# A change to a kernel

A Trainium2 kernel in Tile for eight cores. Each change is traced through the code before it is run; then its result is given, and at the end why.

## The inputs

From the reference program:

~~~python
kernel_name = 'mk_seq_preln_d1_jaxref_r8_7dae99'
_drawn_inputs = setup_float32
def setup_float32(seed: int=0):
    np.random.seed(seed)
    _w = jnp.asarray
    def _L0_attn_setup():
        import jax, jax.numpy as jnp
        import numpy as np
        import math
        DIM_EMB = 128
        DIM_QK = 128
        DIM_V = 128
        NORM_FACT = 1.0 / math.sqrt(DIM_EMB)
        key = jax.random.key(0)
        k0, k1, k2, k3 = jax.random.split(key, 4)
        x = jax.random.normal(k0, (4, 512, DIM_EMB), dtype=jnp.float32)
        s = 1.0 / math.sqrt(DIM_EMB)
        Wq = jax.random.uniform(k1, (DIM_QK, DIM_EMB), jnp.float32, -s, s)
        Wk = jax.random.uniform(k2, (DIM_QK, DIM_EMB), jnp.float32, -s, s)
        Wv = jax.random.uniform(k3, (DIM_V, DIM_EMB), jnp.float32, -s, s)
        return {'x': x, 'Wq': Wq, 'Wk': Wk, 'Wv': Wv}
    _L0_attn_in = _L0_attn_setup()
    def _L0_ffn_setup():
        import jax, jax.numpy as jnp
        import numpy as np
        B, S, D, E = (4, 256, 128, 8)
        H = 2 * D
        key = jax.random.key(0)
        ks = jax.random.split(key, 7)
        s_d = 1.0 / np.sqrt(D)
        s_h = 1.0 / np.sqrt(H)
        return {'x': jax.random.normal(ks[0], (B, S, D), dtype=jnp.float32), 'w_router': jax.random.normal(ks[1], (D, E), dtype=jnp.float32) * s_d, 'b_router': jnp.zeros((E,), dtype=jnp.float32), 'w1': jax.random.normal(ks[2], (E, D, H), dtype=jnp.float32) * s_d, 'b1': jnp.zeros((E, H), dtype=jnp.float32), 'w2': jax.random.normal(ks[3], (E, H, D), dtype=jnp.float32) * s_h, 'b2': jnp.zeros((E, D), dtype=jnp.float32)}
    _L0_ffn_in = _L0_ffn_setup()
    _d = {'L0_attn_x': _L0_attn_in['x'], 'L0_attn_Wq': _L0_attn_in['Wq'], 'L0_attn_Wk': _L0_attn_in['Wk'], 'L0_attn_Wv': _L0_attn_in['Wv'], 'L0_ffn_w_router': _L0_ffn_in['w_router'], 'L0_ffn_b_router': _L0_ffn_in['b_router'], 'L0_ffn_w1': _L0_ffn_in['w1'], 'L0_ffn_b1': _L0_ffn_in['b1'], 'L0_ffn_w2': _L0_ffn_in['w2'], 'L0_ffn_b2': _L0_ffn_in['b2']}
    _x0 = _d['L0_attn_x']
    _d['L0_attn_x'] = jax.random.normal(jax.random.fold_in(jax.random.key(0), 1), (4, 1024, 128), dtype=_x0.dtype)
    del _x0
    return _d
def setup_float32(seed=0):
    import zlib
    import numpy as np
    out = dict(_drawn_inputs(seed))
    spreads = {'L0_ffn_b_router': (0.0, 0.1), 'L0_ffn_b1': (0.0, 0.305), 'L0_ffn_b2': (0.0, 0.1)}
    factors = {}
    for name, (base, spread) in spreads.items():
        noise = np.random.default_rng([zlib.crc32(name.encode()), seed]).standard_normal(out[name].shape)
        drawn = base * np.exp(spread * noise) if base else spread * noise
        out[name] = jnp.asarray(drawn.astype(out[name].dtype))
    for name, factor in factors.items():
        out[name] = (out[name] * factor).astype(out[name].dtype)
    return out
def setup_inputs():
    return {k: jnp.asarray(v).astype(jnp.bfloat16) for k, v in setup_float32(0).items()}
~~~

## The kernel

This version passes the check below.

~~~python
import math
import concourse.bass as bass
from concourse import mybir
from concourse.kernels.custom_comms.operand import get_peer_info
from concourse.libnrt import PhysicalAddress, logical_to_physical_core_id
BF = mybir.dt.bfloat16
F32 = mybir.dt.float32
ACTF = mybir.ActivationFunctionType
ALU = mybir.AluOpType
AX = mybir.AxisListType
EPS = 1e-5
BIG = 1e30
I32 = mybir.dt.int32
PM = (5, 2)
NP = max(PM)
LO = min(PM)
ON_DVE = {(0, 5), (0, 6), (1, 4), (1, 5)}
ENG = (mybir.EngineType.PE, mybir.EngineType.Activation, mybir.EngineType.DVE)
ORDERED = {*ENG, mybir.EngineType.Pool}
NORM2 = 43.0
ON_POOL = {(0, 7), (1, 6), (1, 7)}
R128 = math.sqrt(128.0)
def input_shard_spec():
    return {"L0_attn_x": (("core_a", "core_b"), None, None)}
def kernel(tc, ins, outs):
    nc = tc.nc
    out = outs[0]
    x = ins["L0_attn_x"]
    with (
        tc.sbuf_pool(name="const", bufs=1) as cp,
        tc.sbuf_pool(name="work", bufs=1) as wp,
        tc.psum_pool(name="ps", bufs=1) as pp,
    ):
        def acc(name, dt=F32):
            return pp.tile([128, 512 if dt == F32 else 1024], dt, name=name, tag="acc", bufs=8)
        x_sb = wp.tile([128, 8, 128], BF, name="x_sb")
        xv = x[0].rearrange("(h g p j) d -> h p g (j d)", h=2, g=2, p=128, j=2)
        for h in range(2):
            nc.sync.dma_start(
                out=x_sb[:, 4 * h : 4 * h + 4, :].rearrange("p (g j) d -> p g (j d)", g=2), in_=xv[h])
        nc.scalar.preload_act_table_set("natural_log_exp_and_others")
        wq = cp.tile([128, 128], BF, name="wq")
        wk = cp.tile([128, 128], BF, name="wk")
        wv = cp.tile([128, 128], BF, name="wv")
        nc.scalar.dma_start(out=wq[:], in_=ins["L0_attn_Wq"][:, :])
        nc.scalar.dma_start(out=wk[:], in_=ins["L0_attn_Wk"][:, :])
        nc.scalar.dma_start(out=wv[:], in_=ins["L0_attn_Wv"][:, :])
        w1 = cp.tile([128, 8, 256], BF, name="w1")
        w2 = cp.tile([128, 8, 2, 128], BF, name="w2")
        wr = cp.tile([128, 8], BF, name="wr")
        nc.sync.dma_start(out=w2[:], in_=ins["L0_ffn_w2"].rearrange("e (p c) d -> p e c d", c=2))
        nc.sync.dma_start(out=w1[:], in_=ins["L0_ffn_w1"].rearrange("e d h -> d e h"))
        nc.sync.dma_start(out=wr[:], in_=ins["L0_ffn_w_router"][:, :])
        zz = cp.tile([128, 512], BF, name="zz")
        nc.vector.memset(zz[:], 0.0)
        ones = cp.tile([128, 128], BF, name="ones")
        nc.vector.memset(ones[:], 1.0)
        epsc = cp.tile([128, 1], F32, name="epsc")
        nc.gpsimd.memset(epsc[:], EPS)
        ident = cp.tile([128, 128], BF, name="ident")
        nc.gpsimd.memset(ident[:], 0.0)
        nc.gpsimd.affine_select(
            out=ident[:], in_=ident[:], compare_op=ALU.not_equal, fill=1.0, base=0,
            pattern=[[-1, 128]], channel_multiplier=1,
        )
        def warm(n, name):
            d_ps = acc(name)
            for _ in range(n):
                nc.tensor.matmul(d_ps[:, 0:512], lhsT=zz[:, 0:128], rhs=zz[:], start=True, stop=True)
        b1n = cp.tile([8, 256], BF, name="b1n")
        nc.gpsimd.dma_start(out=b1n[:], in_=ins["L0_ffn_b1"][:, :])
        b2p = cp.tile([128, 128], BF, name="b2p")
        nc.gpsimd.memset(b2p[:], 0.0)
        nc.gpsimd.dma_start(out=b2p[0:8, :], in_=ins["L0_ffn_b2"][:, :])
        brp = cp.tile([128, 8], BF, name="brp")
        nc.gpsimd.memset(brp[:], 0.0)
        nc.gpsimd.dma_start(out=brp[0:1, :], in_=ins["L0_ffn_b_router"][:].unsqueeze(0))
        xown = wp.tile([128, 4, 128], BF, name="xown")
        rev = cp.tile([128, 2, 8], F32, name="rev")
        pv = cp.tile([128, 1], F32, name="pv")
        eye = cp.tile([8, 8], F32, name="eye")
        neg = cp.tile([8, 8], F32, name="neg")
        pen = cp.tile([128, NP, 2, 128], BF, name="pen")
        every = [wp.tile([128, 7, 256], BF, name=f"every{g}") for g in range(2)]
        b1t = cp.tile([128, 2, 8], F32, name="b1t")
        tab = [cp.tile([128, 128], BF, name=f"tab{q}") for q in range(2)]
        tf = [cp.tile([40, 128], F32, name=f"tf{q}") for q in range(2)]
        sel = cp.tile([8, 40], BF, name="sel")
        noth = cp.tile([128, 8, 8], BF, name="noth")
        rb1 = cp.tile([128, 8, 2], BF, name="rb1")
        radj = cp.tile([128, 8 - LO, 2, 40], BF, name="radj")
        for z in (radj, pen, *tab):
            zf = z[:].bitcast(F32)
            nc.vector.memset(zf, 0.0)
        def constants():
            nc.gpsimd.iota(rev[:], pattern=[[0, 2], [-1, 8]], base=8, channel_multiplier=0,
                           allow_small_or_imprecise_dtypes=True)
            nc.gpsimd.memset(pv[:], -1.0)
            for r0 in (0, 32):
                nc.gpsimd.iota(pv[r0 : r0 + 8, :], pattern=[[0, 1]], base=8, channel_multiplier=-1,
                               allow_small_or_imprecise_dtypes=True)
            nc.gpsimd.memset(sel[:], 0.0)
            for r0 in (0, 32):
                nc.gpsimd.tensor_copy(sel[:, r0 : r0 + 8], ident[0:8, 0:8])
            nc.gpsimd.memset(noth[:], -1.0)
            nc.gpsimd.affine_select(out=noth[:], in_=noth[:], compare_op=ALU.not_equal, fill=0.0, base=0,
                                    pattern=[[1, 8], [-1, 8]], channel_multiplier=0)
        def bias_columns():
            b1_ps = acc("b1_ps", BF)
            for c in range(2):
                nc.tensor.transpose(
                    b1_ps[:, c * 8 : c * 8 + 8],
                    b1n[:].rearrange("e (p c) -> e c p", c=2)[:, c, :],
                    ident[0:8, 0:8],
                )
            return b1_ps
        def bias_rest(b1_ps):
            nc.vector.tensor_copy(b1t[:], b1_ps[:, 0:16].rearrange("p (c e) -> p c e", c=2))
            nc.gpsimd.tensor_scalar(out=rb1[:].rearrange("p e c -> p c e"), in0=b1t[:], scalar1=0.0, scalar2=None,
                                    op0=ALU.max)
            for r0 in (0, 32):
                nc.gpsimd.tensor_tensor(
                    out=radj[:, :, :, r0 : r0 + 8],
                    in0=rb1[:, LO:8, :].unsqueeze(3).to_broadcast([128, 8 - LO, 2, 8]),
                    in1=noth[:, LO:8, :].unsqueeze(2).to_broadcast([128, 8 - LO, 2, 8]), op=ALU.mult)
            nc.gpsimd.tensor_copy(eye[:], ident[0:8, 0:8])
            nc.gpsimd.tensor_scalar(out=neg[:], in0=eye[:], scalar1=-1.0, scalar2=BIG, op0=ALU.add, op1=ALU.mult)
            for e in range(NP):
                nc.gpsimd.tensor_scalar(
                    out=pen[0:8, e, :, :], in0=b1n[:].rearrange("e (p c) -> e c p", c=2),
                    scalar1=eye[:, e : e + 1], scalar2=neg[:, e : e + 1], op0=ALU.mult, op1=ALU.add)
        def bias_table(q):
            t_ps = acc(f"t_ps{q}")
            if q == 0:
                nc.tensor.matmul(t_ps[0:40, 0:128], lhsT=sel[:], rhs=b2p[0:8, :], start=True, stop=False)
            es = range(PM[0], 8) if q == 0 else range(PM[1], PM[0])
            for i, (e, c) in enumerate((e, c) for e in es for c in range(2)):
                nc.tensor.matmul(t_ps[0:40, 0:128], lhsT=radj[:, e - LO, c, :], rhs=w2[:, e, c, :],
                                 start=(q == 1 and i == 0), stop=(e == es[-1] and c == 1))
            nc.scalar.copy(tf[q][:], t_ps[0:40, 0:128])
        def split_table(q):
            if q == 1:
                nc.gpsimd.tensor_tensor(out=tf[1][:], in0=tf[1][:], in1=tf[0][:], op=ALU.add)
            nc.gpsimd.tensor_copy(tab[q][0:40, :], tf[q][:])
            nc.gpsimd.tensor_tensor(out=tab[q][32:40, :], in0=tf[q][32:40, :], in1=tab[q][32:40, :], op=ALU.subtract)
        st = wp.tile([128, 8, 3], F32, name="st")
        rs = wp.tile([128, 8], F32, name="rs")
        rl = wp.tile([128, 8], F32, name="rl")
        nm = wp.tile([128, 8], F32, name="nm")
        xh = wp.tile([128, 8, 128], BF, name="xh")
        xt = wp.tile([128, 1024], BF, name="xt")
        a_sb = cp.tile([128, 128], BF, name="a_sb")
        wvt = cp.tile([128, 128], BF, name="wvt")
        gt = wp.tile([128, 512], BF, name="gt")
        def xhat(j, eng):
            if eng is nc.scalar:
                nc.scalar.activation(xh[:, j, :], x_sb[:, j, :], ACTF.Identity,
                                     bias=nm[:, j : j + 1], scale=rs[:, j : j + 1])
            else:
                eng.tensor_scalar(
                    out=xh[:, j, :], in0=x_sb[:, j, :], scalar1=st[:, j, 1:2],
                    scalar2=rs[:, j : j + 1], op0=ALU.subtract, op1=ALU.mult)
        def neg_mean(h):
            hs = slice(4 * h, 4 * h + 4)
            nc.vector.scalar_tensor_tensor(out=nm[:, hs], in0=st[:, hs, 1], scalar=-1.0, in1=rs[:, hs],
                                           op0=ALU.mult, op1=ALU.mult)
        def front():
            half_pe = nc.tensor.partition_id() % 2
            half_g = nc.gpsimd.partition_id() % 2
            warm(6, "warm0")
            for h in range(2):
                hs = slice(4 * h, 4 * h + 4)
                for g in range(2 * h, 2 * h + 2):
                    nc.vector.bn_stats(
                        out=st[:, 2 * g : 2 * g + 2, :].rearrange("p t s -> p (t s)"),
                        in_=x_sb[:, 2 * g : 2 * g + 2, :].rearrange("p t d -> p d t"),
                    )
                nc.scalar.activation(rl[:, hs], st[:, hs, 2], ACTF.Ln, bias=epsc[:], scale=1.0 / 128.0)
                nc.scalar.activation(rs[:, hs], rl[:, hs], ACTF.Exp, scale=-0.5)
            neg_mean(0)
            for j in range(3):
                xhat(j, nc.vector)
            neg_mean(1)
            for j, eng in ((7, nc.gpsimd), (3, nc.scalar), (4, nc.vector), (5, nc.vector), (6, nc.scalar)):
                xhat(j, eng)
            nc.gpsimd.tensor_copy(xown[:], x_sb[:, bass.ds(half_g * 4, 4), :])
            constants()
            a_ps = acc("a_ps")
            nc.tensor.matmul(a_ps[:, 0:128], lhsT=wq[:], rhs=wk[:], start=True, stop=True)
            nc.scalar.copy(a_sb[:], a_ps[:, 0:128])
            xt_ps = [acc(f"xt_ps{h}", BF) for h in range(2)]
            for j in range(8):
                nc.tensor.transpose(xt_ps[j // 4][:, (j % 4) * 128 : (j % 4 + 1) * 128], xh[:, j, :], ident[:])
            wvt_ps = acc("wvt_ps", BF)
            nc.tensor.transpose(wvt_ps[:, 0:128], wv[:], ident[:])
            nc.vector.tensor_copy(xt[:, 0:512], xt_ps[0][:, 0:512])
            nc.vector.tensor_copy(xt[:, 512:1024], xt_ps[1][:, 0:512])
            b1_ps = bias_columns()
            warm(2, "warm1")
            for q, cpy in ((0, nc.scalar.copy), (1, nc.vector.tensor_copy)):
                g_ps = acc(f"g_ps{q}")
                nc.tensor.matmul(g_ps[:, 0:256], lhsT=a_sb[:], rhs=xt[:, bass.ds(half_pe * 512 + q * 256, 256)],
                                 start=True, stop=True)
                cpy(gt[:, 256 * q : 256 * q + 256], g_ps[:, 0:256])
            nc.vector.tensor_scalar(out=wvt[:], in0=wvt_ps[:, 0:128], scalar1=1.0 / R128, scalar2=None, op0=ALU.mult)
            warm(1, "warm2")
            bias_rest(b1_ps)
        va = wp.tile([128, 8, 129], BF, name="va")
        nc.gpsimd.memset(va[:, :, 128:129], 1.0)
        def values(h):
            v_ps = acc(f"v_ps{h}")
            for j in range(4):
                k = 4 * h + j
                nc.tensor.matmul(v_ps[:, j * 128 : (j + 1) * 128], lhsT=xt[:, k * 128 : (k + 1) * 128],
                                 rhs=wvt[:], start=True, stop=True)
            nc.vector.tensor_copy(va[:, 4 * h : 4 * h + 4, 0:128],
                                  v_ps[:].rearrange("p (a b) -> p a b", a=4))
        h1 = wp.tile([128, 4, 128], F32, name="h1")
        rc = wp.tile([128, 4], F32, name="rc")
        st2 = wp.tile([128, 4, 3], F32, name="st2")
        rs2 = wp.tile([128, 4], F32, name="rs2")
        rl2 = wp.tile([128, 4], F32, name="rl2")
        x2 = wp.tile([128, 4, 128], BF, name="x2")
        x2t = wp.tile([128, 512], BF, name="x2t")
        pt = wp.tile([128, 2, 8, 256], BF, name="pt")
        lmx = wp.tile([128, 4], F32, name="lmx")
        dl = wp.tile([128, 4, 8], F32, name="dl")
        sl = wp.tile([128, 4, 8], F32, name="sl")
        ixc = wp.tile([128, 4], BF, name="ixc")
        ex = wp.tile([128, 4, 8], F32, name="ex")
        pr = wp.tile([128, 4], F32, name="pr")
        prs = wp.tile([128, 4], F32, name="prs")
        oht = wp.tile([128, 512], BF, name="oht")
        ixp = {}
        x2m = wp.tile([128, 2, 8, 256], BF, name="x2m")
        hm = wp.tile([128, 2, 8, 2, 256], BF, name="hm")
        fin = [wp.tile([128, 256], BF, name=f"fin{g}") for g in range(2)]
        dg = wp.tile([128, 4, 128], BF, name="dg")
        mx = wp.tile([128, 4, 2], F32, name="mx")
        def true_max():
            for t in range(4):
                for kk in range(2):
                    l_ps = acc(f"l_ps{t}{kk}")
                    nc.tensor.matmul(l_ps[:], lhsT=gt[:, t * 128 : (t + 1) * 128],
                                     rhs=xt[:, kk * 512 : kk * 512 + 512], start=True, stop=True)
                    nc.vector.tensor_reduce(out=mx[:, t, kk : kk + 1], in_=l_ps[:], axis=AX.X, op=ALU.max)
                nc.vector.tensor_tensor(out=mx[:, t, 0:1], in0=mx[:, t, 0:1], in1=mx[:, t, 1:2], op=ALU.max)
                nc.vector.tensor_scalar(out=dg[:, t, :], in0=ident[:], scalar1=mx[:, t, 0:1], scalar2=-1.0,
                                        op0=ALU.mult, op1=ALU.mult)
        def logits(q, kk):
            lt_ps = acc(f"lt_ps{q}{kk}")
            for k2 in range(2):
                k = kk * 2 + k2
                nc.tensor.matmul(lt_ps[:, k2 * 256 : (k2 + 1) * 256], lhsT=xt[:, k * 128 : (k + 1) * 128],
                                 rhs=gt[:, q * 256 : (q + 1) * 256], start=True, stop=True)
            nc.scalar.activation(pt[:, q, 2 * kk : 2 * kk + 2, :].rearrange("p a b -> p (a b)"), lt_ps[:], ACTF.Exp)
        def shifted_logits(k):
            lt_ps = acc(f"ls_ps{k}")
            nc.tensor.matmul(lt_ps[:], lhsT=ones[:], rhs=dg[:].rearrange("p a b -> p (a b)"), start=True, stop=False)
            nc.tensor.matmul(lt_ps[:], lhsT=xt[:, k * 128 : (k + 1) * 128], rhs=gt[:], start=False, stop=True)
            nc.scalar.activation(pt[:, :, k, :], lt_ps[:].rearrange("p (q n) -> p q n", q=2), ACTF.Exp)
        ops = {}
        def slot(d, key, name, again):
            if not again:
                d[key] = acc(name)
            return d[key]
        def mix(t, again, ks=range(8)):
            q, i = t // 2, t % 2
            if ks[0] == 0:
                slot(ops, t, f"o_ps{t}", again and t > 1)
            for k in ks:
                nc.tensor.matmul(ops[t][:, 0:129], lhsT=pt[:, q, k, i * 128 : (i + 1) * 128], rhs=va[:, k, :],
                                 start=(k == 0), stop=(k == 7))
        def inverse(t):
            nc.vector.reciprocal(rc[:, t : t + 1], ops[t][:, 128:129])
        def residual(t):
            nc.vector.scalar_tensor_tensor(
                out=h1[:, t, :], in0=ops[t][:, 0:128], scalar=rc[:, t : t + 1], in1=xown[:, t, :],
                op0=ALU.mult, op1=ALU.add)
        hs = wp.tile([128, 4, 128], F32, name="hs")
        def residual_split(t):
            nc.scalar.activation(hs[:, t, :], ops[t][:, 0:128], ACTF.Copy, scale=rc[:, t : t + 1])
            nc.gpsimd.tensor_tensor(out=h1[:, t, :], in0=hs[:, t, :], in1=xown[:, t, :], op=ALU.add)
        def stats2(q):
            qs = slice(2 * q, 2 * q + 2)
            nc.vector.bn_stats(
                out=st2[:, qs, :].rearrange("p t s -> p (t s)"),
                in_=h1[:, qs, :].rearrange("p t d -> p d t"),
            )
        def xhat2(q):
            x2t_ps = acc(f"x2t_ps{q}", BF)
            for t in range(2 * q, 2 * q + 2):
                nc.vector.tensor_scalar(
                    out=x2[:, t, :], in0=h1[:, t, :], scalar1=st2[:, t, 1:2],
                    scalar2=rs2[:, t : t + 1], op0=ALU.subtract, op1=ALU.mult)
                nc.tensor.transpose(x2t_ps[:, (t - 2 * q) * 128 : (t - 2 * q + 1) * 128], x2[:, t, :], ident[:])
            return x2t_ps
        def evac2(q, x2t_ps):
            nc.vector.tensor_copy(x2t[:, 256 * q : 256 * q + 256], x2t_ps[:, 0:256])
        rps = {}
        def scores(q):
            r_ps = slot(rps, q, f"r_ps{q}", False)
            for t in range(2):
                rr = r_ps[:, t * 8 : t * 8 + 8]
                nc.tensor.matmul(rr, lhsT=x2t[:, q * 256 + t * 128 : q * 256 + (t + 1) * 128], rhs=wr[:],
                                 start=True, stop=False)
                nc.tensor.matmul(rr, lhsT=ones[:], rhs=brp[:], start=False, stop=True)
        def router(q):
            qs = slice(2 * q, 2 * q + 2)
            r_ps = rps[q]
            lg = r_ps[:, 0:16].rearrange("p (a b) -> p a b", a=2)
            nc.vector.tensor_reduce(out=lmx[:, qs], in_=lg, axis=AX.X, op=ALU.max)
            for t in range(2):
                nc.vector.scalar_tensor_tensor(out=sl[:, 2 * q + t, :], in0=lg[:, t, :],
                                               scalar=lmx[:, 2 * q + t : 2 * q + t + 1], in1=rev[:, 0, :],
                                               op0=ALU.is_ge, op1=ALU.mult)
            nc.vector.tensor_reduce(out=ixc[:, qs], in_=sl[:, qs, :], axis=AX.X, op=ALU.max)
            nc.vector.tensor_tensor(out=dl[:, qs, :], in0=lg, in1=lmx[:, qs].unsqueeze(2).to_broadcast([128, 2, 8]),
                                    op=ALU.subtract)
        ixs = wp.tile([128, 2, 256], BF, name="ixs")
        def copy_index(q):
            nc.scalar.copy(ixs[:, q, :], ixp[q][:, 0:256])
        def index(q, again=False):
            ix_ps = slot(ixp, q, f"ix_ps{q}", again)
            for t in range(2):
                nc.tensor.matmul(ix_ps[:, t * 128 : (t + 1) * 128],
                                 lhsT=ixc[:, 2 * q + t : 2 * q + t + 1].to_broadcast([128, 128]), rhs=ident[:],
                                 start=True, stop=True)
        def onehot(q):
            nc.vector.tensor_scalar(out=oht[:, q * 256 : q * 256 + 256], in0=ixp[q][:, 0:256], scalar1=pv[:],
                                    scalar2=None, op0=ALU.is_equal)
        def prob(q):
            qs = slice(2 * q, 2 * q + 2)
            nc.scalar.activation(ex[:, qs, :], dl[:, qs, :], ACTF.Exp)
            nc.vector.tensor_reduce(out=prs[:, qs], in_=ex[:, qs, :], axis=AX.X, op=ALU.add)
            nc.vector.reciprocal(pr[:, qs], prs[:, qs])
        w1v = w1[:].rearrange("p e (h c) -> p e c h", c=2)
        def masked(q, e):
            if (q, e) in ON_POOL:
                m = x2m[:, q, e, :]
                nc.gpsimd.tensor_scalar(out=m, in0=ixs[:, q, :], scalar1=float(8 - e), scalar2=None, op0=ALU.is_equal)
                nc.gpsimd.tensor_tensor(out=m, in0=m, in1=x2t[:, 256 * q : 256 * q + 256], op=ALU.mult)
                return
            nc.vector.scalar_tensor_tensor(
                out=x2m[:, q, e, :], in0=ixp[q][:, 0:256], scalar=float(8 - e),
                in1=x2t[:, 256 * q : 256 * q + 256], op0=ALU.is_equal, op1=ALU.mult)
        def layer1(q, e):
            for c in range(2):
                if c == 0 or (q, e) == (1, 7):
                    hps[q, e, c] = acc(f"h_ps{q}{e}{c}")
                else:
                    hps[q, e, c] = hps[q, e, 0]
                nc.tensor.matmul(hps[q, e, c][:, c * 256 : c * 256 + 256], lhsT=w1v[:, e, c, :], rhs=x2m[:, q, e, :],
                                 start=True, stop=True)
        def relu1(q, e):
            for c in range(2):
                hc = hps[q, e, c][:, c * 256 : c * 256 + 256]
                if (q, e) in ON_DVE or (q, e, c) == (1, 7, 1):
                    nc.vector.tensor_scalar(out=hm[:, q, e, c, :], in0=hc, scalar1=b1t[:, c, e : e + 1], scalar2=0.0,
                                            op0=ALU.add, op1=ALU.max)
                else:
                    nc.scalar.activation(hm[:, q, e, c, :], hc, ACTF.Relu, bias=b1t[:, c, e : e + 1])
        hps = {}
        def open1(q, e, again=False):
            hp = slot(hps, (q, e), f"h_ps{q}{e}", again)
            for c in range(2):
                nc.tensor.matmul(hp[:, c * 256 : c * 256 + 256], lhsT=w1v[:, e, c, :],
                                 rhs=x2t[:, 256 * q : 256 * q + 256], start=(c == 0), stop=False)
        def close1(q, e):
            hp = hps[q, e]
            for c in range(2):
                nc.tensor.matmul(hp[:, c * 256 : c * 256 + 256], lhsT=pen[:, e, c, :],
                                 rhs=oht[:, 256 * q : 256 * q + 256], start=False, stop=(c == 1))
            ho = hm[:, q, e, :, :].rearrange("p c n -> p (c n)")
            if (q, e) in ON_DVE:
                nc.vector.tensor_scalar(out=ho, in0=hp[:], scalar1=0.0, scalar2=None, op0=ALU.max)
            else:
                nc.scalar.activation(ho, hp[:], ACTF.Relu)
        yp = {}
        def layer2(q, e, last=False, ts=None):
            for t in range(2) if ts is None else ts:
                if (q, t) not in yp:
                    yp[q, t] = acc(f"y_ps{q}{t}") if q or not t else yp[q, 0]
                yt = yp[q, t][:, t * 128 : t * 128 + 128]
                own = q == 1
                for c in range(2):
                    nc.tensor.matmul(yt, lhsT=hm[:, q, e, c, t * 128 : (t + 1) * 128], rhs=w2[:, e, c, :],
                                     start=(e == 0 and c == 0 and (own or t == 0)),
                                     stop=(last and c == 1 and (own or t == 1)))
        def lookup(q):
            for t in range(2):
                nc.tensor.matmul(yp[q, t][:, t * 128 : t * 128 + 128],
                                 lhsT=oht[:, q * 256 + t * 128 : q * 256 + (t + 1) * 128], rhs=tab[q][:],
                                 start=False, stop=False)
        def finish(q):
            for t in range(2):
                nc.vector.scalar_tensor_tensor(
                    out=fin[q][:, t * 128 : t * 128 + 128], in0=yp[q, t][:, t * 128 : t * 128 + 128],
                    scalar=pr[:, 2 * q + t : 2 * q + t + 1], in1=h1[:, 2 * q + t, :], op0=ALU.mult, op1=ALU.add)
        sq = wp.tile([128, 512], BF, name="sq")
        inr = wp.tile([128, 4], BF, name="inr")
        flag = wp.tile([128, 1], I32, name="flag")
        def squares():
            nc.vector.tensor_tensor(out=sq[:], in0=gt[:], in1=gt[:], op=ALU.mult)
        def norms():
            n_ps = acc("n_ps")
            for t in range(4):
                nc.tensor.matmul(n_ps[:, t : t + 1], lhsT=sq[:, t * 128 : (t + 1) * 128], rhs=ones[:, 0:1],
                                 start=True, stop=True)
            nc.vector.tensor_scalar(out=inr[:], in0=n_ps[:, 0:4], scalar1=NORM2, scalar2=None, op0=ALU.is_le)
        def verdict():
            c_ps = acc("c_ps")
            nc.tensor.matmul(c_ps[:, 0:4], lhsT=ones[:], rhs=inr[:], start=True, stop=True)
            with nc.allow_low_precision("integers up to 512"):
                nc.vector.tensor_reduce(out=flag[:], in_=c_ps[:, 0:4], axis=AX.X, op=ALU.add)
        def stats2_act(q):
            qs = slice(2 * q, 2 * q + 2)
            nc.scalar.activation(rl2[:, qs], st2[:, qs, 2], ACTF.Ln, bias=epsc[:], scale=1.0 / 128.0)
            nc.scalar.activation(rs2[:, qs], rl2[:, qs], ACTF.Exp, scale=-0.5)
        def attend(again):
            if again:
                true_max()
                for k in range(8):
                    shifted_logits(k)
            else:
                front()
                squares()
                logits(0, 0)
                logits(0, 1)
                values(0)
                logits(0, 2)
                norms()
                values(1)
                logits(0, 3)
                logits(1, 0)
                logits(1, 1)
                verdict()
                mix(0, again, range(4))
                mix(1, again, range(4))
            for t in range(2):
                mix(t, again, range(0 if again else 4, 8))
            for t in range(2):
                inverse(t)
            for t in range(2):
                residual(t)
            if not again:
                logits(1, 2)
                logits(1, 3)
            stats2(0)
            for k in range(0, 8, 2):
                mix(2, again, range(k, k + 2))
                mix(3, again, range(k, k + 2))
            good = None if again else nc.values_load(flag[0:1, 0:1], engines=ENG, min_val=0, max_val=512)
            stats2_act(0)
            return good
        def experts():
            xa = xhat2(0)
            inverse(2)
            inverse(3)
            residual_split(2)
            residual_split(3)
            nc.gpsimd.memset(every[0][:], 0.0)
            evac2(0, xa)
            bias_table(0)
            scores(0)
            for e in range(4):
                open1(0, e)
            router(0)
            index(0)
            open1(0, 4)
            split_table(0)
            stats2(1)
            stats2_act(1)
            onehot(0)
            masked(0, 5)
            copy_index(0)
            bias_table(1)
            masked(0, 7)
            close1(0, 0)
            close1(0, 1)
            xa = xhat2(1)
            layer1(0, 5)
            close1(0, 2)
            masked(0, 6)
            evac2(1, xa)
            close1(0, 3)
            relu1(0, 5)
            scores(1)
            layer2(0, 0)
            close1(0, 4)
            layer1(0, 6)
            split_table(1)
            nc.gpsimd.memset(every[1][:], 0.0)
            router(1)
            layer2(0, 1)
            index(1)
            open1(1, 0)
            lookup(0)
            layer2(0, 2)
            onehot(1)
            masked(1, 2)
            copy_index(1)
            masked(1, 7)
            masked(1, 6)
            layer1(0, 7)
            relu1(0, 6)
            relu1(0, 7)
            open1(1, 1)
            layer2(0, 5)
            layer2(0, 3)
            close1(1, 0)
            masked(1, 3)
            layer1(1, 2)
            relu1(1, 2)
            layer2(0, 4)
            close1(1, 1)
            masked(1, 4)
            layer1(1, 3)
            relu1(1, 3)
            layer2(0, 6)
            masked(1, 5)
            prob(0)
            layer2(0, 7, True)
            layer1(1, 4)
            relu1(1, 4)
            finish(0)
            layer1(1, 5)
            relu1(1, 5)
            layer2(1, 0)
            lookup(1)
            layer1(1, 6)
            relu1(1, 6)
            layer2(1, 1)
            layer1(1, 7)
            relu1(1, 7)
            prob(1)
            for e in range(2, 7):
                layer2(1, e)
            for t in range(2):
                layer2(1, 7, True, (t,))
            finish(1)
        with tc.manual_schedule(engines=ORDERED):
            good = attend(False)
            with tc.If(good < 512):
                attend(True)
            experts()
        ov = out.rearrange("b s d -> (b s d)").rearrange("(r g p f) -> g p r f", r=8, g=2, p=128)
        with tc.collective(replica_groups=[list(range(8))], shared_outs=[e[:] for e in every], sems=2) as cc:
            for arm in tc.SwitchCoreId([mybir.EngineType.Pool], n=128):
                rank = arm.logical % 8
                base = arm.logical - rank
                pas = [PhysicalAddress.from_phys(logical_to_physical_core_id(base + r, arm.node_id_4),
                                                 node_id=arm.node_id_4) for r in range(8)]
                for g in range(2):
                    if rank:
                        peer = get_peer_info(pas[rank], pas[0])
                        cc.remote_dma(every[g][:, rank - 1, :], fin[g][:], remote_sem=cc.sems[g],
                                      pid=peer.peer_pid, routing_id=peer.peer_routing_id, dma_engine_mask=peer.peer_dma_mask)
                    else:
                        if g == 0:
                            cc.wait_entry_barrier(synchronizes=[e[:] for e in every])
                        inc = sum(bin(get_peer_info(pas[r], pas[0]).peer_dma_mask).count("1")
                                  for r in range(1, 8))
                        cc.wait_inc(cc.sems[g], inc, acquire=[every[g][:]])
        with tc.manual_schedule(engines={mybir.EngineType.SP}):
            nc.sync.dma_start(out=ov[0][:, 0, :], in_=fin[0][:])
            nc.sync.dma_start(out=ov[0][:, 1:8, :], in_=every[0][:])
            nc.sync.dma_start(out=ov[1][:, 0, :], in_=fin[1][:])
            nc.sync.dma_start(out=ov[1][:, 1:8, :], in_=every[1][:])
~~~

## The check

Each version is built for the chip and then run in the instruction-level simulator with its race detector on. The run must end, and the outputs must be finite and agree with the reference within bounds. A version can fail by a data race, a semaphore race, a deadlock, NaN or inf, wrong values, a read of memory that it has not written, or a refusal by the build. The simulator fills memory that was never written with NaN and refuses most reads of bytes that still belong to an earlier tile. Tile gives a tile its slot at its first write; tiles of one tag take their slots in the order in which the code first writes them, while other ready work may be reordered; a deadlock over slots is found when the kernel is built.

## Change 1, to the kernel above

~~~diff
--- before.py
+++ after.py
@@ -18,7 +18,7 @@
 ENG = (mybir.EngineType.PE, mybir.EngineType.Activation, mybir.EngineType.DVE)
 ORDERED = {*ENG, mybir.EngineType.Pool}
 NORM2 = 43.0
-ON_POOL = {(0, 7), (1, 6), (1, 7)}
+ON_POOL = {(0, 7), (1, 7)}
 R128 = math.sqrt(128.0)
 def input_shard_spec():
     return {"L0_attn_x": (("core_a", "core_b"), None, None)}
@@ -137,6 +137,8 @@
             for i, (e, c) in enumerate((e, c) for e in es for c in range(2)):
                 nc.tensor.matmul(t_ps[0:40, 0:128], lhsT=radj[:, e - LO, c, :], rhs=w2[:, e, c, :],
                                  start=(q == 1 and i == 0), stop=(e == es[-1] and c == 1))
+            return t_ps
+        def copy_table(q, t_ps):
             nc.scalar.copy(tf[q][:], t_ps[0:40, 0:128])
         def split_table(q):
             if q == 1:
@@ -417,6 +419,7 @@
             qs = slice(2 * q, 2 * q + 2)
             nc.scalar.activation(rl2[:, qs], st2[:, qs, 2], ACTF.Ln, bias=epsc[:], scale=1.0 / 128.0)
             nc.scalar.activation(rs2[:, qs], rl2[:, qs], ACTF.Exp, scale=-0.5)
+        tps = []
         def attend(again):
             if again:
                 true_max()
@@ -446,6 +449,8 @@
             if not again:
                 logits(1, 2)
                 logits(1, 3)
+                tps.append(bias_table(0))
+                nc.gpsimd.memset(every[0][:], 0.0)
             stats2(0)
             for k in range(0, 8, 2):
                 mix(2, again, range(k, k + 2))
@@ -459,22 +464,23 @@
             inverse(3)
             residual_split(2)
             residual_split(3)
-            nc.gpsimd.memset(every[0][:], 0.0)
+            copy_table(0, tps[0])
+            split_table(0)
+            nc.gpsimd.memset(every[1][:], 0.0)
+            tps.append(bias_table(1))
+            copy_table(1, tps[1])
             evac2(0, xa)
-            bias_table(0)
             scores(0)
             for e in range(4):
                 open1(0, e)
             router(0)
             index(0)
             open1(0, 4)
-            split_table(0)
             stats2(1)
             stats2_act(1)
             onehot(0)
             masked(0, 5)
             copy_index(0)
-            bias_table(1)
             masked(0, 7)
             close1(0, 0)
             close1(0, 1)
@@ -490,7 +496,7 @@
             close1(0, 4)
             layer1(0, 6)
             split_table(1)
-            nc.gpsimd.memset(every[1][:], 0.0)
+            prob(0)
             router(1)
             layer2(0, 1)
             index(1)
@@ -501,7 +507,6 @@
             masked(1, 2)
             copy_index(1)
             masked(1, 7)
-            masked(1, 6)
             layer1(0, 7)
             relu1(0, 6)
             relu1(0, 7)
@@ -519,11 +524,11 @@
             relu1(1, 3)
             layer2(0, 6)
             masked(1, 5)
-            prob(0)
+            masked(1, 6)
             layer2(0, 7, True)
             layer1(1, 4)
+            finish(0)
             relu1(1, 4)
-            finish(0)
             layer1(1, 5)
             relu1(1, 5)
             layer2(1, 0)
~~~

### Trace

1. The diff, hunk by hunk.
 - `ON_POOL` loses `(1, 6)`, so `masked(1, 6)` takes the DVE branch and reads `ixp[1]` (PSUM) instead of `ixs`.
 - `bias_table` returns `t_ps`; the ACT copy becomes `copy_table(q, t_ps)`. Buffers: `tf[q]`, tag `acc`.
 - `tps = []` is added.
 - `attend(False)` gains `tps.append(bias_table(0))` and the Pool memset of `every[0]`, after `logits(1, 3)`.
 - `experts()` opens with `copy_table(0)`, `split_table(0)`, the memset of `every[1]`, `bias_table(1)` and `copy_table(1)`; the old places are removed.
 - `prob(0)` moves to before `router(1)`.
 - `masked(1, 6)` moves to after `masked(1, 5)`.
 - `finish(0)` moves to before `relu1(1, 4)`.

2. `masked(1, 6)` on DVE. The line is `in0=ixp[q][:, 0:256], scalar=float(8 - e), in1=x2t[:, 256 * q : ...]`, so the compare is with 2.0 and one tensor input is PSUM, one SBUF. The Trainium skill's PSUM page allows VectorE one PSUM tensor input. The output `x2m[:, 1, 6, :]` is bf16 in SBUF. `index(1)` wrote 256 columns of `ix_ps1` earlier and `evac2(1, xa)` wrote the `x2t` half. Its reader `layer1(1, 6)` comes several lines later. Legal, and written before it is read.

3. Does Pool still have what it needs? `masked(1, 7)` reads `ixs[:, 1, :]`, which `copy_index(1)` writes one line above. `masked(0, 7)` follows `copy_index(0)` likewise. Nothing else read the `(1, 6)` Pool result.

4. `bias_table(0)` inside `attend(False)`: are its operands written? It uses `sel` (in `constants()`), `b2p` (Pool memset, then DMA), `radj` (zeroed by DVE, filled in `bias_rest`) and `w2` (DMA). `front()` calls both writers before any `logits`. PM[0] is 5, so e runs 5, 6, 7 and `radj` index e − LO runs 3, 4, 5 of 6. The first matmul has `start=True`, and the last, e = 7 with c = 1, has `stop=True`. The group owns its bank; intervening matmuls go to other tiles. Closed.

5. Is `t_ps0` right after the `tc.If`? `attend(True)` skips the append, because it sits under `if not again`; hence `tps[0]` is the tile written unconditionally, and `tps[1]` is appended in `experts()`. Both arms reach `copy_table(0, tps[0])` with the same tile.

6. Can `t_ps0`, held across the If, starve the arm of slots? Tag `acc` has 8. Held over the If are `t_ps0`, `o_ps2` and `o_ps3`, as `slot(ops, t, ..., again and t > 1)` keeps the last two. Five slots are left.
 - `true_max`: each `l_ps` is released by the DVE reduce right after it; 8 tiles cycle through five slots.
 - `shifted_logits`: each `ls_ps` is released by its ACT Exp.
 - `mix(0)` and `mix(1)` write new `o_ps0` and `o_ps1`: 3 + 2 = 5 live, then `residual` frees two.
 The tiles from before the If (`lt_ps`, `v_ps`, `n_ps`, `c_ps`, the first `o_ps0` and `o_ps1`) have their last readers before it. Maximum is well under 8.

7. Slots in `experts()`, with a tile live until its last reader in code order.
 - Entry: t0, o2, o3 = 3. x2t0 makes 4. After `residual_split` and `copy_table(0)` only x2t0 remains. t1 makes 2, freed by `copy_table(1)`; `evac2` leaves 0.
 - r0 1, h00 to h03 5, `router(0)` frees r0 (4), ix0 5, h04 6.
 - `close1` of 0 and 1: 4. x2t1 5, h05 6. Close 2, `masked(0, 6)` (last read of ix0), evac, close 3 and `relu1(0, 5)` leave h04. r1 2, y0 3; close 4 leaves 2; h06 3.
 - `router(1)` 2, ix1 3, h10 4, h07 5; the two relus leave 3. Then ix1 lives on to the moved `masked(1, 6)`: h11 4, close 10 leaves 3, h12 4, and so on down to y0 alone.
 - h14 2, `finish(0)` frees y0; y10 and y11, then h17 with two tiles, stay at 4 or fewer.
 The peak is 6, so no first write needs a release that stands later on a blocked queue.

8. Could the ordered queues wait in a ring? Every added wait points backward in code order. ACT `copy_table(1)` waits on PE `bias_table(1)`, which waits on `radj` and the `x2t_ps0` transposes ahead of it; those wait on DVE `x2`, which waits on `stats2_act(0)`, already ahead on ACT. Pool `split_table(0)` waits on ACT `copy_table(0)`, issued just before. DVE in `prob(0)` waits on ACT Exp, which stands behind `close1(0, 0..4)`; these need `oht`, `pen` and matmuls, all earlier. No ring.

9. Table data. `split_table(0)` reads `tf[0]` after `copy_table(0)`, and writes `tab[0]` rows 0:40. `split_table(1)` stays in place: it reads `tf[1]` (now copied earlier) and `tf[0]`, which `split_table(0)` does not alter. `bias_table(1)` covers e = 2, 3, 4 with `radj` indices 0 to 2 and `start` at i = 0. Sums are as before. `lookup(0)` and `lookup(1)` follow their splits.

10. `prob(0)` earlier: `dl[:, 0:2, :]` was written by `router(0)`. `router(1)` writes only slices 2:4 of `dl`, so no value is clobbered. `pr[:, 0:2]` is ready before `finish(0)`.

11. `finish(0)` before `relu1(1, 4)`: it reads `yp[0, t]` after `layer2(0, 7, True)`, whose e = 7 term is the last in code order. `relu1(1, 4)` is on DVE and touches `h_ps140` and `hm`, disjoint from `fin[0]`. `layer2(1, 4)` still comes later. Does the y bank hold? In q = 0 both t halves share one bank, with `start` only at e = 0, c = 0, t = 0; the Trainium skill's PSUM page says the second group then finds clear bits and overwrites. That order is untouched.

12. Memsets of `every[0]` and `every[1]` move earlier on Pool, with no reader in between. Peers' `remote_dma` comes in the later collective, which names both tiles in `shared_outs`, and rank 0 calls `wait_entry_barrier(synchronizes=...)` after them. The If arm has no Pool instruction, so `values_load` over `ENG` still covers every engine in it.

13. Weighing: no read lacks a writer, no bank is shared by new accesses, and no slot count exceeds 8. The riskiest new access is the ACT read of `t_ps0` past the If; it closes by `tps.append(bias_table(0))` under `if not again`, with three slots held of eight. The forecast is a pass.

Verdict before the run: it passes the check (chance of passing: 92 in 100).

### Result

The version deadlocked.

~~~text
concourse.bass_interp.DeadlockException: Deadlock detected!
Tile l_ps00_400 (needed by I-399, BassTileConditionalBlock from kernel.py::549) is waiting for a slot of tag 'acc' of pool 'ps' (bufs=8); only 3 of that tag's slots are held (by o_ps2_367, o_ps3_370, t_ps0_357), but this control-flow block can't start until as many are free as its body uses.
If the tiles on a line above must be live at the same time, raise bufs= for their tag or give some of them another tag.
Core 0, ins I-506, InstTensorScalarPtr from kernel.py::295 deadlocked waiting for instruction I-484, InstTensorScalarPtr from kernel.py::279 to complete in instruction I-506
Core 0, ins I-506, InstTensorScalarPtr from kernel.py::295 deadlocked waiting for instruction I-486, InstBNStats from kernel.py::288 to complete in instruction I-506
Core 0, ins I-506, InstTensorScalarPtr from kernel.py::295 deadlocked waiting for instruction I-504, InstActivation from kernel.py::421 to complete in instruction I-506
Core 0, ins I-506, InstTensorScalarPtr from kernel.py::295 deadlocked waiting for instruction I-399, BassTileConditionalBlock from kernel.py::549 to start in instruction I-506
Core 0, ins I-507, InstMatmult from kernel.py::298 deadlocked waiting for instruction I-506, InstTensorScalarPtr from kernel.py::295 to complete in instruction I-507
Core 0, ins I-507, InstMatmult from kernel.py::298 deadlocked waiting for instruction I-474, InstMatmult from kernel.py::274 to start in instruction I-507
Core 0, ins I-507, InstMatmult from kernel.py::298 deadlocked waiting for instruction I-399, BassTileConditionalBlock from kernel.py::549 to start in instruction I-507
Core 0, ins I-508, InstTensorScalarPtr from kernel.py::295 deadlocked waiting for instruction I-486, InstBNStats from kernel.py::288 to complete in instruction I-508
Core 0, ins I-508, InstTensorScalarPtr from kernel.py::295 deadlocked waiting for instruction I-485, InstTensorScalarPtr from kernel.py::279 to complete in instruction I-508
[cut]
~~~

## Trying a fix

The message says that block I-399, the `tc.If`, cannot start: `l_ps00_400` needs a slot of `acc`, and `o_ps2_367`, `o_ps3_370` and `t_ps0_357` hold 3 of 8. By the message, it can't start until as many slots are free as its body uses. Five are too few. The passing kernel held only `o_ps2` and `o_ps3`, so six suffice; step 6 wrongly let the arm cycle through five. `tps.append(bias_table(0))` in `attend(False)` writes `t_ps0` before the If, while its only reader, `copy_table(0, tps[0])`, stands behind it in `experts()`. The release waits for the block and the block for the release. The other printed waits, I-506 to I-508, lead back to I-399 or to one another; the list is cut. A repair must read `t_ps0` out before the If. Copying it there keeps the early table matmuls; `tf[0]` lies in SBUF outside `acc`.

~~~diff
--- before.py
+++ after.py
@@ -451,4 +451,5 @@
                 logits(1, 3)
                 tps.append(bias_table(0))
+                copy_table(0, tps[0])
                 nc.gpsimd.memset(every[0][:], 0.0)
             stats2(0)
@@ -465,5 +466,4 @@
             residual_split(2)
             residual_split(3)
-            copy_table(0, tps[0])
             split_table(0)
             nc.gpsimd.memset(every[1][:], 0.0)
~~~

With the ACT copy right after `bias_table(0)`, `t_ps0` is free before the If, and again only `o_ps2` and `o_ps3` are held: six slots are open, as in the passing kernel. The copy waits for `w2`, `sel`, `b2p` and `radj`, whose writers stand earlier, and no earlier work waits for it. `split_table(0)` still reads `tf[0]` later. A fault in the other moves, hidden until now, is the remaining risk; the recount in `experts()` stays at six or fewer. Chance of passing: 90 in 100.

The patched version passed the check.

The run confirms that the block builds once `t_ps0` is read before it, though the version was not run on a chip. The patch cures the fault. ACT now waits for `bias_table(0)` before `stats2_act(0)` and the If. "A repair must read `t_ps0` out before the If" is too strict: writing `t_ps0` after the If, as the passing kernel does, also leaves six slots free, but gives up the early table matmuls. "lead back to I-399 or to one another" is a guess for I-508, whose printed lines name only I-486 and I-485.

## Why change 1 failed

The deciding rule is in the message: a control-flow block "can't start until as many are free as its body uses"; the slots that the body's own `o_ps2` and `o_ps3` already hold count toward these, as the passing kernel's six free slots show. Before the change `bias_table(0)` was written and copied in `experts()`, after the If, so its tile held no slot when the block started. The two `o_ps` tiles must stay held, because `mix` with `again and t > 1` rewrites them in the arm.

On a chip. The build stops while the instructions are being ordered, so no program exists and nothing reaches a chip.

The trace in hindsight. Step 6 asked the right question and named the three holders, then closed it with "Maximum is well under 8". It assumed that the arm takes slots one at a time and recycles them: "8 tiles cycle through five slots". By that rule, the test was whether as many slots are free at the start, or already held by the body's own tiles, as the body uses, not a running count of live tiles.

Step 8 is also false: "Every added wait points backward in code order". The If's wait for a slot points forward, to `copy_table(0, tps[0])`. Step 13 repeats the error by counting "three slots held of eight" as a closure. The recount of step 7 starts after the block, so its peak of 6 could not show the fault. In the patched version its entry count is 2 instead of 3. Step 1 also misplaces `copy_table(0)`: `experts()` opens with `xhat2(0)`, and the copy comes after `residual_split(3)`. The deadlock does not turn on that.

To carry over. When a change keeps a pool tile alive across a `tc.If`, check that as many slots of that tag as the block's body uses are left free or already held by the body's own tiles, as `o_ps2` and `o_ps3` are here. Only if too few are left is a cure needed, such as reading a tile out before the block, first writing it after it, or giving it another tag; `o_ps2` and `o_ps3` are read behind this block without harm.
